# A change to a kernel

A Trainium2 kernel in raw Bass. Each change is traced through the code before it is run; then its result is given, and at the end why.

## The inputs

The reference program's inputs, by name, type and shape:

~~~text
x: float32 [32, 128, 256]
ctx_1024: float32 [32, 128, 256]
mask_BxS2_ik0: int32 [32, 128]
g_xattn: float32 [2]
g_ffn: float32 [2]
L0_xattn_W_Q: float32 [256, 256]
L0_xattn_b_Q: float32 [256]
L0_xattn_W_K: float32 [256, 256]
L0_xattn_b_K: float32 [256]
L0_xattn_W_V: float32 [256, 256]
L0_xattn_b_V: float32 [256]
L0_xattn_W_O: float32 [256, 256]
L0_xattn_b_O: float32 [256]
L0_ffn_router_w: float32 [256, 8]
L0_ffn_router_b: float32 [8]
L0_ffn_W1: float32 [8, 256, 1024]
L0_ffn_b1: float32 [8, 1024]
L0_ffn_W2: float32 [8, 1024, 256]
L0_ffn_b2: float32 [8, 256]
L1_xattn_Wq: float32 [256, 256]
L1_xattn_Wk: float32 [256, 256]
L1_xattn_Wv: float32 [256, 256]
L1_ffn_router_w: float32 [8, 256]
L1_ffn_w_gate: float32 [8, 512, 256]
L1_ffn_w_up: float32 [8, 512, 256]
L1_ffn_w_down: float32 [8, 256, 512]
~~~

## The kernel

This version passes the check below. Parts that the changes do not touch are left out, as marked.

~~~python
from contextlib import ExitStack
import numpy as np
import concourse.bass as bass
from concourse import mybir
F32 = mybir.dt.float32
F32R = mybir.dt.float32r
I32 = mybir.dt.int32
U32 = mybir.dt.uint32
ACT = mybir.ActivationFunctionType
ALU = mybir.AluOpType
AX = mybir.AxisListType
B, S, D, NH, DK = 32, 128, 256, 16, 16
T = B * S
E = 8
F0, F1 = 1024, 512
G = 4
NG = B // G
TS = 256
REG = T + TS
NT = (2 * T - E) // TS + E
ROW = D + 2
W0N = 2 * F0 + 8 * D + 8
W1N = 2 * 2 * F1 + 4 * D
EPS = 1e-5
JIT = 0.02
MAGIC = 0x5F3759DF
NEG_L, NEG_R = 320000.0, 3125.0
NPB, NPT = 3, 3
SHIFT = ((0, 0, 0, 0), (0, 0, 0, 0))
C_ID, C_UT, C_ONE, C_CAUS = 0, 128, 256, 384
C_IOTA = 512
C_REG = C_IOTA + 32
C_LT = C_REG + 32
C_TILE = C_LT + 64
C_TOK = C_TILE + NT - E
C_PAD = C_TOK + 2 * B
NC_ = C_PAD + ROW
def constants():
# ... lines 39 to 44 left out
    c[:, C_IOTA:C_IOTA + 32] = np.tile(np.arange(E), G)
    c[:, C_REG:C_REG + 32] = np.tile(np.arange(E) * REG, G)
# ... lines 47 to 55 left out
    def __init__(self, sem=None, val=None):
        self.sem, self.val, self.used = sem, val, False
class Queue:
    def __init__(self, sem):
        self.sem, self.ops = sem, []
    def __call__(self, fn, *waits):
        tok = Tok(self.sem)
        self.add(fn, waits, tok)
        return tok
    def dma(self, fn, done, *waits):
        tok = done.next()
        self.add(fn, waits, tok)
        return tok
    def add(self, fn, waits, tok):
        flat = []
        for w in waits:
            flat += [x for x in w if x is not None] if isinstance(w, (list, tuple)) else ([] if w is None else [w])
        for w in flat:
            w.used = True
        self.ops.append((fn, flat, tok))
    def number(self):
        n = 0
        for _, _, tok in self.ops:
            if tok.sem is self.sem and tok.used:
                n += 1
                tok.val = n
# ... lines 82 to 98 left out
    def __init__(self, sem):
        self.sem, self.n = sem, 0
    def next(self):
        self.n += 16
        return Tok(self.sem, self.n)
class Ring:
    def __init__(self, bufs):
        self.bufs, self.last, self.i = bufs, [[] for _ in bufs], -1
    def take(self):
        self.i = (self.i + 1) % len(self.bufs)
        was = self.last[self.i]
        self.last[self.i] = []
        return self.bufs[self.i], was, self.last[self.i]
def program(nc, A):
    ctx = ExitStack()
    with ctx:
        def sb(name, shape, dt=F32):
            return ctx.enter_context(nc.sbuf_tensor(name, shape, dt))
        def sem(name):
            return ctx.enter_context(nc.semaphore(name))
        def done(name):
            return Done(sem(name))
        xs_d = nc.dram_tensor("xs_scr", (E * REG, ROW), F32, kind="Internal").ap()
        ys_d = nc.dram_tensor("ys_scr", (2 * T, D), F32, kind="Internal").ap()
        xs1_d = nc.dram_tensor("xs1_scr", (E * REG, ROW), F32, kind="Internal").ap()
        ys1_d = nc.dram_tensor("ys1_scr", (2 * T, D), F32, kind="Internal").ap()
        cst = sb("cst", [128, NC_])
        X = sb("X", [128, B, D])
        KXR = sb("KXR", [128, 2 * 4096], F32R)
        PTR = sb("PTR", [128, 4096], F32R)
        VA = sb("VA", [128, 3, 2, NH, 17])
        WR = sb("WR", [128, 4, 2, 2, D], F32R)
        QR = sb("QR", [128, 2, 2, 2, 512], F32R)
# ... lines 132 to 134 left out
        XR = sb("XR", [128, 2, G, ROW])
        OT = sb("OT", [128, 2, 2, 2, 128], F32R)
        U4 = sb("U4", [128, 4 * ROW + 4 * D])
        MK = sb("MK", [128, 2, G, 128], F32R)
        IR = sb("IR", [128, 128], F32R)
# ... lines 140 to 142 left out
        bo = sb("bo", [128, D])
        gt = sb("gt", [128, 4])
        th = sb("th", [128, 4])
        xi = sb("xi", [128, 2, 2], I32)
        xg = sb("xg", [128, 2, 2])
        st6 = sb("st6", [128, 2, G, 6])
        mv = sb("mv", [128, 2, G, 2])
        rs = sb("rs", [128, 2, 4, G])
        rsi = sb("rsi", [128, 2, 2, G], I32)
        mx = sb("mx", [128, 4, 4])
        rec = sb("rec", [128, 2, NH])
        LG = sb("LG", [128, G, E])
        m8 = sb("m8", [128, G, 8])
        i8 = sb("i8", [128, G, 8], U32)
        i8f = sb("i8f", [128, 2, G])
        MM = sb("MM", [128, 2, G, E])
        SEL = sb("SEL", [128, G, E])
        rt = sb("rt", [128, 8, G, E])
        PX = sb("PX", [128, G, E])
        PM = sb("PM", [128, 2, G, E])
        PF = sb("PF", [128, 2, G])
        PI = sb("PI", [128, 2, 2, G], I32)
        GA = sb("GA", [128, 2, 2, B])
        CR = sb("CR", [128, B + 1, E])
# ... lines 167 to 173 left out
        KX = KXR[:, :].rearrange("p (r z m h k) -> p r z m h k", r=2, z=2, m=2, h=8)
        KXF = KXR[:, :].bitcast(F32).rearrange("p (r n) -> p r n", r=2)
        XS = QR[:, 0, :, 0, :]
        WH = KXR[:, 0:4096]
        WL = KXR[:, 4096:8192]
        HH = PTR[:, 0:2048].rearrange("p (f n) -> p f n", f=8)
        HL = PTR[:, 2048:4096].rearrange("p (f n) -> p f n", f=8)
        XT = PTR[:, 0:2048].rearrange("p (z t n) -> p z t n", z=2, t=2)
        CT = PTR[:, 2048:4096].rearrange("p (z t n) -> p z t n", z=2, t=2)
        b2s = XR[:, :, :, :].rearrange("p k g d -> p (k g d)")[:, 3 * 2 * D:4 * 2 * D].rearrange("p (r d) -> p r d", r=2)
        WS = XR[:, :, :, :].rearrange("p k g d -> p (k g d)")[:, 0:4 * 2 * D].rearrange("p (w t n) -> p w t n", w=4, t=2)
        KT = U1[:, 0:4096].bitcast(F32R).rearrange("p (r b z m k) -> p r b z m k", r=2, b=G, z=2, m=2)
        LT = U2[:, 0:1024].rearrange("p (t n) -> p t n", t=2)
        XN = U2[:, 1024:2048].rearrange("p (g d) -> p g d", g=G)
        XR2 = U2[:, 2040:4104].rearrange("p (k g d) -> p k g d", k=2, g=G)
        CX = U2[:, 2048:4096].rearrange("p (r t n) -> p r t n", r=2, t=2)
        PB = U3[:, 0:NPB * 512].rearrange("p (r h k) -> p r h k", r=NPB, h=4)
        PT = U3[:, NPB * 512:(NPB + NPT) * 512].rearrange("p (r h k) -> p r h k", r=NPT, h=4)
        MI = U3[:, 3072:3584].bitcast(I32).rearrange("p (g k) -> p g k", g=G)
        MF = U3[:, 3584:4096].rearrange("p (g k) -> p g k", g=G)
        HB = U3[:, 0:4096].rearrange("p (r f n) -> p r f n", r=2, f=8)
        YF = [u[:, i * 2048:(i + 1) * 2048].rearrange("p (k g d) -> p k g d", k=2, g=G) for u in (U1, U2, U3) for i in range(2)]
        YL = U4[:, 0:8 * D].rearrange("p (r k d) -> p r k d", r=4, k=2)
        ON = U4[:, 4 * D:6 * D].rearrange("p (r d) -> p r d", r=2)
        xt = U4[:, 0:4 * ROW].rearrange("p (r a d) -> p r a d", r=2, a=2)
        yo = U4[:, 4 * ROW:4 * ROW + 4 * D].rearrange("p (r a d) -> p r a d", r=2, a=2)
        PS = [ctx.enter_context(nc.psum_tensor(f"ps{i}", [128, 512], F32)) for i in range(8)]
# ... lines 201 to 220 left out
        def load(dst, src, d=d_w):
            tw.append(sp.dma(lambda e: e.dma_start(dst, src), d))
        xin = A["x"].rearrange("b s d -> s b d")
        t_x = {}
        def load_x(g):
            t_x[g] = sp.dma(lambda e: e.dma_start(X[:, g * G:(g + 1) * G, :], xin[:, g * G:(g + 1) * G, :]), d_x)
# ... lines 227 to 244 left out
        o_ring = Ring([PS[5]])
        def mm(out, lhsT, rhs, first, last):
            return lambda e: e.matmul(out, lhsT, rhs, start=first, stop=last)
        def halves(dst_h, dst_l, src, waits, waits_dst):
            th_ = act(lambda e: e.activation(dst_h, src, ACT.Copy), waits, waits_dst)
            return low(dst_h, dst_l, src, th_)
        def low(dst_h, dst_l, src, t_high, q=dve):
            return q(lambda e: e.tensor_tensor(dst_l, src, dst_h.bitcast(F32), ALU.subtract), t_high)
        def product(o, left, right, first, last, *waits):
            (wh, wl), (xh, xl) = left, right
            pe(mm(o, wh, xh, first, False), *waits)
            pe(mm(o, wh, xl, False, False))
            return pe(mm(o, wl, xh, False, last))
        last = {}
        def users(key):
            return last.setdefault(key, [])
        def fresh(key):
            was = last.get(key, [])
            last[key] = []
            return was
        def rsqrt_start(r, js, t_stats):
            v = rs[:, r, 0, js]
            t0 = dve(lambda e: e.tensor_scalar(v, mv[:, r, js, 1], EPS, None, ALU.add), t_stats, fresh(("rs", r, js.start)))
            t1 = dve(lambda e: e.tensor_scalar(rsi[:, r, 0, js], v.bitcast(I32), 1, None, ALU.arith_shift_right), t0)
            return dve(lambda e: e.tensor_scalar(rsi[:, r, 1, js], rsi[:, r, 0, js], -1.0, float(MAGIC), ALU.mult, ALU.add), t1)
        def rsqrt_steps(r, js, tc, n, q):
            v, y, a, b = (rs[:, r, i, js] for i in range(4))
            for k in n:
                cur = y if k else rsi[:, r, 1, js].bitcast(F32)
                ta = q(lambda e, c=cur: e.tensor_tensor(a, c, c, ALU.mult), tc)
                tb = q(lambda e: e.tensor_tensor(b, a, v, ALU.mult), ta)
                tb = q(lambda e: e.tensor_scalar(b, b, -0.5, 1.5, ALU.mult, ALU.add), tb)
                tc = q(lambda e, c=cur: e.tensor_tensor(y, c, b, ALU.mult), tb)
            return tc
        def attention_phase(L, t_ysc, also):
# ... lines 280 to 286 left out
            t_scat = []
            t_wq = dve(lambda e: e.tensor_scalar(WS[:, 0], WS[:, 0], -0.25, None, ALU.mult), t_wl[L])
            t_ws = []
            for i in range((4, 3)[L]):
# ... lines 291 to 293 left out
            def out_bias():
                if L == 1:
                    return
                bank, was, now = misc.take()
                tb = dve(lambda e: e.tensor_copy(ON[:, 0].rearrange("p (t n) -> p t n", t=2), bqk[:, 2, :, None].to_broadcast([128, 2, 128])), t_load)
                for t in range(2):
                    tp = pe(mm(bank[:, 0:D], ON[:, 0, t * 128:(t + 1) * 128], WS[:, 3, t], t == 0, t == 1), tb, was, t_load)
                users("xr").append(tp)
                users(("on", 0)).append(tp)
                t1 = dve(lambda e: e.tensor_tensor(bo[:, :], bo[:, :], bank[:, 0:D], ALU.add), tp)
                now.append(t1)
                t_bo.append(dve(lambda e: e.tensor_scalar(bo[:, :], bo[:, :], th[:, 0:1], None, ALU.mult), t1, t_th))
            put_off = []
            def load_y(b):
                r = b % 2
                stage[("yl", b)] = sp.dma(lambda e: e.dma_start(
                    YL[:, r], ys_d.rearrange("(k b p) d -> p b k d", k=2, p=128)[:, b]), d_yl[r],
                    t_ysc, fresh(("yl", r)))
            def add_y(b):
                r = b % 2
                t1 = (pool if b >= G else dve)(lambda e: e.tensor_tensor(YL[:, r, 0], YL[:, r, 0], YL[:, r, 1], ALU.add), stage[("yl", b)])
                t2 = dve(lambda e: e.tensor_tensor(X[:, b], X[:, b], YL[:, r, 0], ALU.add), t1)
                users(("yl", r)).append(t2)
                t_xup[("in", b)] = t2
            def load_ctx(g):
                r = g % 2
                stage[("ctx", g)] = sp.dma(lambda e: e.dma_start(
                    CX[:, r], A["ctx_t"].rearrange("(t p) n -> p t n", p=128)[:, :, g * 512:(g + 1) * 512]), d_ctx[r], fresh(("cx", r)))
                if L == 1:
                    stage[("mi", g)] = sp.dma(lambda e: e.dma_start(
                        MI[:, :, :], A["mask_BxS2_ik0"][g * G:(g + 1) * G, :].rearrange("b s -> (b s)").partition_broadcast(128)
                        .rearrange("p (b s) -> p b s", b=G)), d_mi, fresh("mi"))
            def stats1(b):
                g, j = b // G, b % G
                t1 = dve(lambda e: e.bn_stats(st6[:, 0, j], X[:, b]), t_x[g] if L == 0 else t_xup[("in", b)], fresh(("st", 0, j)))
                stage[("st1", b)] = dve(lambda e: e.bn_aggr(mv[:, 0, j], st6[:, 0, j]), t1, fresh(("mv", 0, j)))
            def scale1(g):
                stage[("rs1", g)] = rsqrt_start(0, slice(0, G), [stage[("st1", g * G + j)] for j in range(G)])
            def steps1(g, n):
                stage[("rs1", g)] = rsqrt_steps(0, slice(0, G), stage[("rs1", g)], n, pool if g else dve)
            def norm1(g):
                tl_ = []
                wx = fresh("xn")
                for j in range(G):
                    b = g * G + j
                    tl_.append(dve(lambda e, b=b, j=j: e.tensor_scalar(XN[:, j], X[:, b], mv[:, 0, j, 0:1], rs[:, 0, 1, j:j + 1], ALU.subtract, ALU.mult),
                                   stage[("rs1", g)], wx))
                    users(("mv", 0, j)).append(tl_[-1])
                users(("rs", 0, 0)).extend(tl_)
                t_ln1[g] = tl_
            def mask(g):
                if L == 0:
                    return
                r = g % 2
                ta = pool(lambda e: e.tensor_scalar(MF, MI, -NEG_R, NEG_R, ALU.mult, ALU.add), stage[("mi", g)], fresh("mf"))
                users("mi").append(ta)
                ca = cst[:, None, C_CAUS:C_CAUS + 128].to_broadcast([128, G, 128])
                stage[("mk", g)] = dve(lambda e: e.tensor_tensor(MK[:, r], MF, ca, ALU.add), ta, fresh(("mk", r)))
                users("mf").append(stage[("mk", g)])
            def transposed(src, t, waits_src):
                bank, was, now = misc.take()
                for j in range(G):
                    tp = pe(lambda e, j=j: e.transpose(bank[:, j * 128:(j + 1) * 128], src[:, j, t * 128:(t + 1) * 128], ident),
                            waits_src, was, t_load)
                return bank, tp, now
            def prep_t(g, t):
                bank, tp, now = transposed(XN[:, :, :], t, t_ln1[g])
                ta = act(lambda e: e.activation(XT[:, 0, t], bank[:, :], ACT.Copy), tp, fresh("xt"))
                users("xn").append(tp)
                def rest():
                    tl_ = low(XT[:, 0, t], XT[:, 1, t], bank[:, :], ta)
                    now.append(tl_)
                    stage.setdefault(("xt", g), []).append(tl_)
                put_off.append(rest)
            def prep_ct(g):
                r = g % 2
                ta = act(lambda e: e.activation(CT[:, 0], CX[:, r], ACT.Copy), stage[("ctx", g)], fresh("ct"))
                stage[("ct", g)] = low(CT[:, 0], CT[:, 1], CX[:, r], ta, pool if g else dve)
                users(("cx", r)).append(stage[("ct", g)])
            def proj(dh, dl, w, src, m, t_src, waits_dst, bias, into):
# ... lines 374 to 379 left out
                if L == 0:
                    ta = act(lambda e: e.activation(dh, o, ACT.Identity, bias=bias[:, m:m + 1]), tp, waits_dst, t_bq)
                else:
                    ta = act(lambda e: e.activation(dh, o, ACT.Copy), tp, waits_dst)
                def rest():
                    if L == 0:
                        tl_ = dve(lambda e: e.scalar_tensor_tensor(dl, o, bias[:, m:m + 1], dh.bitcast(F32), ALU.add, ALU.subtract), ta)
                    else:
                        tl_ = low(dh, dl, o, ta)
                    now.append(tl_)
                    into.append(tl_)
                put_off.append(rest)
                return tp
            def prep_q(g, m):
                q = [QR[:, g % 2, z, m].rearrange("p (b k) -> p b k", b=G) for z in range(2)]
                tp = proj(*q, 0, XT, m, stage[("xt", g)], fresh(("qt", g % 2)), bqk[:, 0, :], t_q.setdefault(g, []))
                users("xt").append(tp)
            def prep_k(g, m):
                r = g % 2
                tp = proj(KT[:, r, :, 0, m], KT[:, r, :, 1, m], 1, CT, m, stage[("ct", g)], fresh(("kt", r)), bqk[:, 1, :],
                          stage.setdefault(("kt", g), []))
                users("ct").append(tp)
            def spread_k(b):
                g, j = b // G, b % G
                r, v = g % 2, b % 2
                w = fresh(("kx", v))
                for h in range(8):
                    hs = slice(16 * h, 16 * h + 16)
                    tk = sp.dma(lambda e, h=h, hs=hs: e.dma_start(
                        KX[hs, v, :, :, h, :].rearrange("p z m k -> p (z m) k").bitcast(F32),
                        KT[hs, r, j].rearrange("p z m k -> p (z m) k").bitcast(F32)),
                        d_k[v], stage[("kt", g)], w, t_kz)
                users(("kt", r)).append(tk)
                t_k[b] = tk
# ... lines 414 to 426 left out
            def where(i):
                b = i // 4
                return b, b // G, b % G, (i // 2) % 2, i % 2
# ... lines 430 to 444 left out
            def maxima(i):
                bank, ts, now = t_s[i]
                r = i % 4
                t_m[i] = dve(lambda e: e.tensor_reduce(mx[:, r], bank[:, :].rearrange("p (h k) -> p h k", h=4), AX.X, ALU.min),
                             ts, fresh(("mx", r)))
            def shift(i):
                if not SHIFT[L][i % 4]:
                    return
                r, pb = i % 4, i % NPB
                bank, ts, now = t_s[i]
                t_m[i] = dve(lambda e: e.tensor_tensor(PB[:, pb], bank[:, :].rearrange("p (h k) -> p h k", h=4),
                                                       mx[:, r, :, None].to_broadcast([128, 4, 128]), ALU.subtract), t_m[i], fresh(("pb", pb)))
                now.append(t_m[i])
                users(("mx", r)).append(t_m[i])
            def probs(i):
                r, pb = i % 4, i % NPB
                bank, ts, now = t_s[i]
                if SHIFT[L][i % 4]:
                    t_p[i] = act(lambda e: e.activation(PB[:, pb], PB[:, pb], ACT.Exp, scale=-1.0), t_m[i])
                    return
                wp = fresh(("pb", pb))
                for h in range(4):
                    t_p[i] = act(lambda e, h=h: e.activation(PB[:, pb, h], bank[:, h * 128:(h + 1) * 128], ACT.Exp,
                                                             bias=mx[:, r, h:h + 1], scale=-1.0), t_m[i], wp)
                now.append(t_p[i])
                users(("mx", r)).append(t_p[i])
            def turn(i):
                pb = i % NPB
                bank, was, now = pt_ring.take()
                for h in range(4):
                    tp = pe(lambda e, h=h: e.transpose(bank[:, h * 128:(h + 1) * 128], PB[:, pb, h], ident), was, t_p[i])
                users(("pb", pb)).append(tp)
                t_pt[i] = (bank, tp, now)
            def turned(i):
                pr = i % NPT
                bank, tp, now = t_pt[i]
                t_pt[i] = act(lambda e: e.activation(PT[:, pr].rearrange("p h k -> p (h k)"), bank[:, :], ACT.Copy), tp, fresh(("pt", pr)))
                now.append(t_pt[i])
# ... lines 483 to 523 left out
                def rest():
                    stage[("ot", b)] = low(oh, ol, bank[:, 0:256], ta)
                    now.append(stage[("ot", b)])
                put_off.append(rest)
            def out_proj(b):
# ... lines 529 to 536 left out
                def rest():
                    t_xup[b] = dve(lambda e: e.scalar_tensor_tensor(X[:, b], bank[:, 0:256], gate_x, X[:, b], ALU.mult, ALU.add), tp, stage[("xb", b)])
                    now.append(t_xup[b])
                put_off.append(rest)
            def stats2(b):
                j = b % G
                t1 = dve(lambda e: e.bn_stats(st6[:, 1, j], X[:, b]), t_xup[b], fresh(("st", 1, j)))
                stage[("st2", b)] = dve(lambda e: e.bn_aggr(mv[:, 1, j], st6[:, 1, j]), t1, fresh(("mv", 1, j)))
            def xr_(g):
                return (XR, "xr") if g < NG - 1 else (XR2, "xr2")
            def of(g, js):
                n = js.stop - js.start
                return slice(g * G + js.start, g * G + js.stop), n, (g, js.start)
            def scale2(g, js):
                bs, n, k = of(g, js)
                stage[("rs2", k)] = rsqrt_start(1, js, [stage[("st2", b)] for b in range(bs.start, bs.stop)])
            def steps2(g, js, n):
                k = of(g, js)[2]
                stage[("rs2", k)] = rsqrt_steps(1, js, stage[("rs2", k)], n, dve if g == NG - 1 else pool)
            def norm2(g, js):
                bs, n, k = of(g, js)
                tl_ = []
                wx = fresh(xr_(g)[1]) if js.start == 0 else []
                for j in range(js.start, js.stop):
                    tl_.append(dve(lambda e, j=j: e.tensor_scalar(
                        xr_(g)[0][:, 0, j, 0:D], X[:, g * G + j], mv[:, 1, j, 0:1], rs[:, 1, 1, j:j + 1], ALU.subtract, ALU.mult),
                        stage[("rs2", k)], wx))
                    users(("mv", 1, j)).append(tl_[-1])
                    users(("rs", 1, js.start)).append(tl_[-1])
                stage[("xr", k)] = tl_
                stage[("wx", k)] = wx
            def copy2(g, js):
                bs, n, k = of(g, js)
                tl_, wx = stage[("xr", k)], stage[("wx", k)]
                more = [act(lambda e: e.activation(xr_(g)[0][:, 1, js, 0:D], xr_(g)[0][:, 0, js, 0:D], ACT.Copy), tl_[-1], wx)]
                for z in range(2):
                    tok = cst[:, C_TOK + z * B + bs.start:C_TOK + z * B + bs.stop]
                    more.append(pool(lambda e, z=z, tok=tok: e.tensor_scalar(xr_(g)[0][:, z, js, D:D + 1].rearrange("p g o -> p (g o)"),
                                                                             tok, 1.0, None, ALU.mult), wx, t_load))
                stage[("xr1", k)] = tl_ + more
            def logits(g, js, t):
                k = of(g, js)[2]
                bank, was, now = misc.take()
                cs = slice(js.start * 128, js.stop * 128)
                for j in range(js.start, js.stop):
                    tp = pe(lambda e, j=j: e.transpose(bank[:, j * 128:(j + 1) * 128], xr_(g)[0][:, 0, j, t * 128:(t + 1) * 128], ident),
                            stage[("xr", k)], was, t_load)
                ta = act(lambda e: e.activation(LT[:, t, cs], bank[:, cs], ACT.Copy), tp, fresh("lt") if js.start == 0 else None)
                now.append(ta)
                users(xr_(g)[1]).append(tp)
                stage.setdefault(("xt2", k), []).append(ta)
            def logits2(g, js):
                bs, n, k = of(g, js)
                bank, was, now = misc.take()
# ... lines 591 to 596 left out
                def rest():
                    w = fresh("lg") if js.start == 0 else None
                    if L == 0:
                        t = dve(lambda e: e.tensor_tensor(LG[:, js], lb, rb[:, None, :].to_broadcast([128, n, E]), ALU.add), tp, w, t_load)
                    else:
                        t = dve(lambda e: e.tensor_copy(LG[:, js], lb), tp, w)
                    now.append(t)
                    stage[("lg", k)] = t
                put_off.append(rest)
            def route(g, js):
                bs, n, k = of(g, js)
                t = stage[("lg", k)]
                first_ = js.start == 0
                tm = [dve(lambda e, j=j: e.max(m8[:, j], LG[:, j]), t) for j in range(js.start, js.stop)]
                ti = [dve(lambda e, j=j: e.max_index(i8[:, j], m8[:, j], LG[:, j]), tm[j - js.start]) for j in range(js.start, js.stop)]
                tf = dve(lambda e: e.tensor_copy(i8f[:, :, js].rearrange("p k g -> p g k"), i8[:, js, 0:2]), ti)
                io = cst[:, C_IOTA:C_IOTA + n * E].rearrange("p (g e) -> p g e", g=n)
                tk = [dve(lambda e, z=z: e.tensor_tensor(MM[:, z, js], io, i8f[:, z, js, None].to_broadcast([128, n, E]), ALU.is_equal),
                          tf, fresh(("mm", z)) if first_ else None) for z in range(2)]
                stage[("sel", k)] = dve(lambda e: e.tensor_tensor(SEL[:, js], MM[:, 0, js], MM[:, 1, js], ALU.add), tk, fresh("sel") if first_ else None)
                stage[("top", k)] = tm, tk
                users("lg").extend(ti)
            def gates(g, js):
                bs, n, key = of(g, js)
                t = stage[("lg", key)]
                tm, tk = stage[("top", key)]
                v1, v2 = m8[:, js, 0], m8[:, js, 1]
                w = fresh("rt") if js.start == 0 else None
                if L == 0:
                    a = rt[:, 0, js, 0]
                    t1 = dve(lambda e: e.tensor_tensor(a, v2, v1, ALU.subtract), tm, w)
                    stage[("gt", key)] = act(lambda e: e.activation(rt[:, 1, js, 0], a, ACT.Exp), t1)
                    return
                tneg = dve(lambda e: e.tensor_scalar(rt[:, 0, js], LG[:, js], -1.0, None, ALU.mult), t, w)
                tabs = dve(lambda e: e.tensor_tensor(rt[:, 0, js], LG[:, js], rt[:, 0, js], ALU.max), tneg)
                te = []
                for k in range(2):
                    vb = m8[:, js, k:k + 1].to_broadcast([128, n, E])
                    a, f, x_ = rt[:, 1 + 3 * k, js], rt[:, 2 + 3 * k, js], rt[:, 3 + 3 * k, js]
                    ta = dve(lambda e, a=a, vb=vb: e.tensor_tensor(a, LG[:, js], vb, ALU.subtract), tm, tabs)
                    tf1 = dve(lambda e, f=f, vb=vb: e.tensor_tensor(f, rt[:, 0, js], vb, ALU.max), tabs, tm)
                    tf2 = dve(lambda e, f=f: e.tensor_scalar(f, f, -JIT, None, ALU.mult), tf1)
                    tf3 = dve(lambda e, f=f, a=a: e.tensor_tensor(f, a, f, ALU.is_ge), tf2, ta)
                    ta2 = dve(lambda e, a=a: e.tensor_scalar(a, a, 0.0, None, ALU.min), tf3)
                    te.append(act(lambda e, a=a, x_=x_: e.activation(x_, a, ACT.Exp), ta2))
                    if k == 1:
                        tq = dve(lambda e, f=f: e.scalar_tensor_tensor(f, MM[:, 0, js], 0.0, f, ALU.is_equal, ALU.mult), tf3, tk)
                    users("lg").append(ta)
                stage[("gt", key)] = te, tq
            def gates2(g, js):
                gs, n, key = of(g, js)
                if L == 0:
                    t3 = dve(lambda e: e.tensor_scalar(rt[:, 2, js, 0], rt[:, 1, js, 0], 1.0, None, ALU.add), stage[("gt", key)])
                    t4 = dve(lambda e: e.reciprocal(GA[:, 0, 0, gs], rt[:, 2, js, 0]), t3)
                    t5 = dve(lambda e: e.tensor_tensor(GA[:, 0, 1, gs], GA[:, 0, 0, gs], rt[:, 1, js, 0], ALU.mult), t4)
                    users("rt").append(t5)
                    stage[("ga", key)] = [t4, t5]
                    return
                te, tq = stage[("gt", key)]
                for k in range(2):
                    f, x_ = rt[:, 2 + 3 * k, js], rt[:, 3 + 3 * k, js]
                    tg_ = dve(lambda e, f=f, x_=x_: e.tensor_tensor(x_, x_, f, ALU.mult), te[k], tq)
                    ts_ = dve(lambda e, x_=x_, k=k: e.tensor_reduce(rt[:, 7, js, k], x_, AX.X, ALU.add), tg_)
                    tr = dve(lambda e, k=k: e.reciprocal(GA[:, 1, k, gs], rt[:, 7, js, k]), ts_)
                    users("rt").append(tr)
                    stage.setdefault(("ga", key), []).append(tr)
            def rows2(g, js):
                gs, n, key = of(g, js)
                for k in range(2):
                    stage[("xr1", key)].append(dve(lambda e, k=k: e.tensor_scalar(
                        xr_(g)[0][:, k, js, D + 1:D + 2].rearrange("p g o -> p (g o)"), GA[:, L, k, gs], th[:, 2 + L:3 + L], None, ALU.mult),
                        stage[("ga", key)], stage[("wx", key)], t_th))
            def rank(g, js):
                bs, n, k = of(g, js)
                bank, was, now = misc.take()
                sv = SEL[:, js].rearrange("p g e -> p (g e)")
                pe(mm(bank[:, 0:n * E], cst[:, C_UT:C_UT + 128], sv, True, True), was, stage[("sel", k)])
                tp = pe(mm(bank[:, 32:32 + n * E], cst[:, C_ONE:C_ONE + 128], sv, True, True))
                users("sel").append(tp)
                stage[("rk", k)] = bank, now, tp
            def rank2(g, js):
                bs, n, k = of(g, js)
                bank, now, tp = stage[("rk", k)]
                tc = t_cr[-1]
# ... lines 681 to 692 left out
                stage[("pi", k)] = dve(lambda e: e.tensor_copy(PI[:, r, :, js], PF[:, :, js]), t4, fresh(("pi", r)) if js.start == 0 else None)
            def scatter(g, js, z, j):
                r, k = g % 2, of(g, js)[2]
                ts = pool.dma(lambda e: e.indirect_dma_start(
                    xsd, bass.IndirectOffsetOnAxis(ap=PI[:, r, z, j:j + 1], axis=0), xr_(g)[0][:, z, j, :], None),
                    d_sc[r], stage[("pi", k)], stage[("xr1", k)])
                if z == 1 and j == js.stop - 1:
                    users(xr_(g)[1]).append(ts)
                    users(("pi", r)).append(ts)
                    t_scat.append(ts)
            def free_xr2():
                users("xr2").extend(fresh(("cx", 0)) + fresh(("cx", 1)) + fresh("xn"))
            t_cr = [dve(lambda e: e.memset(CR[:, 0], 0.0))]
            NU = 4 * B
            work = {}
            def at(step, fn, *a, early=False):
                work.setdefault((step, early), []).append((fn, a))
            for g in range(NG):
                s0 = 16 * (g - 1)
                at(s0 - 4, load_ctx, g)
                if L == 0 and g:
                    at(s0 - 8, load_x, g)
                at(s0 - 2, prep_ct, g)
                at(s0 + 0, prep_k, g, 0)
                at(s0 + 2, prep_k, g, 1)
                for j in range(G):
                    b = g * G + j
                    at(4 * b - 8, spread_k, b)
                    if L == 1:
                        at(s0 - 5 + j, load_y, b)
                        at(s0 - 3 + j, add_y, b)
                    at(s0 - 2 + j, stats1, b)
                at(s0 + 2, scale1, g)
                at(s0 + 2, steps1, g, (0, 1))
                at(s0 + 3, steps1, g, (2,))
                at(s0 + 5, norm1, g)
                at(s0 + 5, mask, g)
                at(s0 + 6, prep_t, g, 0)
                at(s0 + 6, prep_t, g, 1)
                at(s0 + 8, prep_q, g, 0)
                at(s0 + 10, prep_q, g, 1)
                at(s0 + 12, prep_v, g, 0)
                at(s0 + 14, prep_v, g, 1)
                for j in range(G):
                    b = g * G + j
                    at(4 * b + 6, normal, b, early=True)
                    at(4 * b + 7, turn_o, b)
                    at(4 * b + 9, out_proj, b)
                    at(4 * b + 11, stats2, b)
                parts = [slice(0, G)] if g < NG - 1 else [slice(0, G - 1), slice(G - 1, G)]
                for js in parts:
                    e0 = 16 * g + 4 * js.stop + 8
                    e1, d = (e0 + 8, (2, 4, 5)) if g < NG - 2 else (e0 + 6, (1, 2, 3))
                    at(e0, scale2, g, js)
                    at(e0, steps2, g, js, (0, 1))
                    at(e0 + 1, steps2, g, js, (2,))
                    at(e0 + 3, norm2, g, js)
                    at(e0 + 4, copy2, g, js)
                    at(e0 + 4, logits, g, js, 0)
                    at(e0 + 5, logits, g, js, 1)
                    at(e1, logits2, g, js)
                    at(e1 + d[0], route, g, js)
                    at(e1 + d[0], gates, g, js)
                    at(e1 + d[1], rank, g, js)
                    at(e1 + d[1], gates2, g, js)
                    at(e1 + d[2], rows2, g, js)
                    at(e1 + d[2], rank2, g, js)
                    for n, (z, j) in enumerate([(z, j) for z in range(2) for j in range(js.start, js.stop)]):
                        at(e1 + d[2] + n // 2, scatter, g, js, z, j)
            at(16 * (NG - 1), free_xr2)
            at(1, out_bias)
            for step, fn in also:
                at(step, fn)
            first, end = min(k[0] for k in work), max(k[0] for k in work)
            def on(fn, i):
                if 0 <= i < NU:
                    fn(i)
# ... lines 770 to 785 left out
        def pad_rows(L, t_cr):
            xsd = (xs_d, xs1_d)[L]
            t17 = dve(lambda e: e.tensor_tensor(tl[:, 3], CR[:, B], cst[:, C_REG:C_REG + E], ALU.add), t_cr)
            t18 = dve(lambda e: e.tensor_copy(pdi[:, :], tl[:, 3]), t17)
            pad = cst[:, C_PAD:C_PAD + ROW]
            def pads(x, q):
                def put(e):
                    v = e.value_load(pdi[0:1, x:x + 1], min_val=0, max_val=E * REG - TS)
                    return e.dma_start(xsd[bass.ds(v, TS), :].rearrange("(a p) d -> p a d", a=2),
                                       pad[:, None, :].to_broadcast([128, 2, ROW]))
                return q.dma(put, d_pad[x], t18, t_load)
            return pads
# ... lines 798 to 819 left out
        def moe_phase(L):
            xsd, ysd = (xs_d, xs1_d)[L], (ys_d, ys1_d)[L]
            WB = [U1, U2]
            WN = (W0N, W1N)[L]
            wsrc = A[("wpack0", "wpack1")[L]]
            NF = (8, 4)[L]
# ... lines 826 to 832 left out
            NQ, FW = O2 // (F0, F1)[L], (F0, F1)[L] // 2
            dn = [(x, x + NF * D // 2) for x in (O2, O2 + NF * D // 2)]
            def fetch(i, t_tl, *waits):
                r = i % 2
                def w(e):
                    v = i if i < E else e.value_load(tvi[0:1, 0, i - E:i - E + 1], min_val=0, max_val=E - 1)
                    return e.dma_start(WB[r][:, 0:WN], wsrc[bass.ds(v, 1)].rearrange("e p n -> p (e n)"))
                t_wt[i] = [sp.dma(w, d_fw[r], t_tl if i >= E else None, fresh(("w", r)), *waits)]
            def fetch_x(i, t_tl, *waits):
                r = i % 2
                def xl(e):
                    v = i * REG if i < E else e.value_load(tvi[0:1, 1, i - E:i - E + 1], min_val=0, max_val=E * REG - TS)
                    return e.dma_start(xt[:, r], xsd[bass.ds(v, TS), :].rearrange("(a p) d -> p a d", a=2))
                t_xl[i] = sp.dma(xl, d_fx[r], t_tl if i >= E else None, fresh(("xtile", r)), *waits)
            def fetch_b2(i, t_tl, *waits):
                r = i % 2
                def w2(e):
                    v = i if i < E else e.value_load(tvi[0:1, 0, i - E:i - E + 1], min_val=0, max_val=E - 1)
                    return e.dma_start(b2s[:, r], A["L0_ffn_b2"][bass.ds(v, 1)].rearrange("e n -> (e n)").partition_broadcast(128))
                if L == 0:
                    t_b2[i] = sp.dma(w2, d_b2[r], t_tl if i >= E else None, fresh(("b2", r)), *waits)
            def split(i, part, waits):
                def of(w):
                    if part in up:
                        return w[:, 0:O2].rearrange("p (q f) -> p q f", q=NQ)[:, :, part * FW:(part + 1) * FW]
                    return w[:, part[0]:part[1]]
                src, wh, wl = of(WB[i % 2]), of(WH), of(WL)
                th_ = act(lambda e: e.activation(wh, src, ACT.Copy), t_wt[i], waits)
                q = pool if part in (up[0], dn[1]) else dve
                tl_ = q(lambda e: e.tensor_tensor(wl, src, wh.bitcast(F32), ALU.subtract), th_)
                users(("w", i % 2)).append(tl_)
                return tl_
# ... lines 865 to 879 left out
            def up_parts(i, z, t, f):
                r = i % 2
                c = z * 2 * F1 + t * (F0, F1)[L] + f * 128
                return ((WH[:, c:c + 128], WL[:, c:c + 128]),
                        (XS[:, 0, t * 256:t * 256 + 256], XS[:, 1, t * 256:t * 256 + 256]))
# ... lines 885 to 923 left out
            def parts_of_h(r, f, t_h):
                w = t_down.get("last", t_first.get("hh"))
                th_ = dve(lambda e: e.tensor_copy(HH[:, f:f + 2], HB[:, r, f:f + 2]), t_h, w)
                tl_ = dve(lambda e: e.tensor_tensor(HL[:, f:f + 2], HB[:, r, f:f + 2], HH[:, f:f + 2].bitcast(F32), ALU.subtract), th_)
                users(("hb", r)).append(tl_)
                return tl_
# ... lines 930 to 962 left out
            def first_weights():
                fetch(0, None, fresh(("kt", 0)), fresh(("kt", 1)))
            def first_split(n):
                if n == 0:
                    t_first["kx"] = fresh(("kx", 0)) + fresh(("kx", 1))
                t_first.setdefault(parts[n][0], []).append(split(0, parts[n][1], t_first["kx"]))
# ... lines 969 to 998 left out
                    def half_way():
                        if i + 1 < NT:
                            t_up[i + 1].append(split(i + 1, 0, t_hid[i][0]))
# ... lines 1002 to 1017 left out
        def everything(*qs):
            out = []
            for q in qs:
                for _, _, tok in reversed(q.ops):
                    if tok.sem is q.sem:
                        out.append(tok)
                        break
            return out
# ... lines 1026 to 1031 left out
        for key in (("cx", 0), ("cx", 1), "mi", "mf", "lt", "xn", "xt", "ct", ("on", 0), ("on", 1), ("qt", 0), ("qt", 1), ("kt", 0), ("kt", 1), *(("pb", i) for i in range(NPB)), *(("pt", i) for i in range(NPT))):
# ... lines 1033 to 1063 left out
        def _(e):
            sp.play(e)
        @block.gpsimd
        def _(e):
            pool.play(e)
        @block.scalar
        def _(e):
            act.play(e)
            e.wait_ge(d_out.sem, d_out.n)
        @block.vector
        def _(e):
            dve.play(e)
        @block.tensor
        def _(e):
            pe.play(e)
def kernel(**inputs):
# ... lines 1080 to 1084 left out
    def rows(w):
        e, k, n = w.shape
        return w.reshape(e, k // 128, 128, n).transpose(0, 2, 1, 3).reshape(e, 128, -1)
    def flip(w):
        return w.transpose(0, 2, 1)
# ... lines 1090 to 1105 left out
    for n, a in data.items():
        a = _np.ascontiguousarray(a)
        arrays[f"in_{n}"] = a
        aps[n] = nc.dram_tensor(f"in_{n}", a.shape, _mybir.dt.from_np(a.dtype), kind="ExternalInput").ap()
    aps["out"] = nc.dram_tensor("out_0", (B, S, D), _mybir.dt.float32, kind="ExternalOutput").ap()
# ... lines 1111 to 1114 left out
~~~

## The check

Each version is built for the chip and then run in the instruction-level simulator with its race detector on. The run must end, and the outputs must be finite and agree with the reference within bounds. A version can fail by a data race, a semaphore race, a deadlock, NaN or inf, wrong values, a read of memory that it has not written, or a refusal by the build. The simulator fills memory that was never written with NaN and refuses most reads of bytes that still belong to an earlier tile. The race detector takes semaphore waits and drains, with what follows from them, as order. Queue order serves between TensorE's matmuls and transposes, except in the row-tile case below; on another engine it does not order a compute instruction's write after an earlier compute instruction's read, whatever the distance. It also counts as data races, when nothing orders them, two engines on one PSUM bank and 32-partition quadrant, reads included; two matmuls from different row tiles of one tiling mode into one bank and quadrant; and two Pool instructions in which different Q7 cores both read or both write the same 16 partitions, the cores being counted from each operand's start partition. A wait on an engine's compute instruction covers its earlier compute instructions. Most reads of SBUF or PSUM bytes last written under another tensor's name are refused, padding included.

## Change 1, to the kernel above

~~~diff
--- before.py
+++ after.py
@@ -146,7 +146,7 @@
         xi = sb("xi", [128, 2, 2], I32)
         xg = sb("xg", [128, 2, 2])
         st6 = sb("st6", [128, 2, G, 6])
-        mv = sb("mv", [128, 2, G, 2])
+        mv = sb("mv", [128, 3, G, 2])
         rs = sb("rs", [128, 2, 4, G])
         rsi = sb("rsi", [128, 2, 2, G], I32)
         mx = sb("mx", [128, 4, 4])
@@ -262,9 +262,9 @@
             was = last.get(key, [])
             last[key] = []
             return was
-        def rsqrt_start(r, js, t_stats):
+        def rsqrt_start(r, m, js, t_stats):
             v = rs[:, r, 0, js]
-            t0 = dve(lambda e: e.tensor_scalar(v, mv[:, r, js, 1], EPS, None, ALU.add), t_stats, fresh(("rs", r, js.start)))
+            t0 = dve(lambda e: e.tensor_scalar(v, mv[:, m, js, 1], EPS, None, ALU.add), t_stats, fresh(("rs", r, js.start)))
             t1 = dve(lambda e: e.tensor_scalar(rsi[:, r, 0, js], v.bitcast(I32), 1, None, ALU.arith_shift_right), t0)
             return dve(lambda e: e.tensor_scalar(rsi[:, r, 1, js], rsi[:, r, 0, js], -1.0, float(MAGIC), ALU.mult, ALU.add), t1)
         def rsqrt_steps(r, js, tc, n, q):
@@ -328,7 +328,7 @@
                 t1 = dve(lambda e: e.bn_stats(st6[:, 0, j], X[:, b]), t_x[g] if L == 0 else t_xup[("in", b)], fresh(("st", 0, j)))
                 stage[("st1", b)] = dve(lambda e: e.bn_aggr(mv[:, 0, j], st6[:, 0, j]), t1, fresh(("mv", 0, j)))
             def scale1(g):
-                stage[("rs1", g)] = rsqrt_start(0, slice(0, G), [stage[("st1", g * G + j)] for j in range(G)])
+                stage[("rs1", g)] = rsqrt_start(0, 0, slice(0, G), [stage[("st1", g * G + j)] for j in range(G)])
             def steps1(g, n):
                 stage[("rs1", g)] = rsqrt_steps(0, slice(0, G), stage[("rs1", g)], n, pool if g else dve)
             def norm1(g):
@@ -337,7 +337,7 @@
                 for j in range(G):
                     b = g * G + j
                     tl_.append(dve(lambda e, b=b, j=j: e.tensor_scalar(XN[:, j], X[:, b], mv[:, 0, j, 0:1], rs[:, 0, 1, j:j + 1], ALU.subtract, ALU.mult),
-                                   stage[("rs1", g)], wx))
+                                   stage[("rs1", g)], stage[("st1", g * G + j)], wx))
                     users(("mv", 0, j)).append(tl_[-1])
                 users(("rs", 0, 0)).extend(tl_)
                 t_ln1[g] = tl_
@@ -541,7 +541,7 @@
             def stats2(b):
                 j = b % G
                 t1 = dve(lambda e: e.bn_stats(st6[:, 1, j], X[:, b]), t_xup[b], fresh(("st", 1, j)))
-                stage[("st2", b)] = dve(lambda e: e.bn_aggr(mv[:, 1, j], st6[:, 1, j]), t1, fresh(("mv", 1, j)))
+                stage[("st2", b)] = dve(lambda e: e.bn_aggr(mv[:, 1 + b // G % 2, j], st6[:, 1, j]), t1, fresh(("mv", 1 + b // G % 2, j)))
             def xr_(g):
                 return (XR, "xr") if g < NG - 1 else (XR2, "xr2")
             def of(g, js):
@@ -549,7 +549,7 @@
                 return slice(g * G + js.start, g * G + js.stop), n, (g, js.start)
             def scale2(g, js):
                 bs, n, k = of(g, js)
-                stage[("rs2", k)] = rsqrt_start(1, js, [stage[("st2", b)] for b in range(bs.start, bs.stop)])
+                stage[("rs2", k)] = rsqrt_start(1, 1 + g % 2, js, [stage[("st2", b)] for b in range(bs.start, bs.stop)])
             def steps2(g, js, n):
                 k = of(g, js)[2]
                 stage[("rs2", k)] = rsqrt_steps(1, js, stage[("rs2", k)], n, dve if g == NG - 1 else pool)
@@ -559,9 +559,9 @@
                 wx = fresh(xr_(g)[1]) if js.start == 0 else []
                 for j in range(js.start, js.stop):
                     tl_.append(dve(lambda e, j=j: e.tensor_scalar(
-                        xr_(g)[0][:, 0, j, 0:D], X[:, g * G + j], mv[:, 1, j, 0:1], rs[:, 1, 1, j:j + 1], ALU.subtract, ALU.mult),
-                        stage[("rs2", k)], wx))
-                    users(("mv", 1, j)).append(tl_[-1])
+                        xr_(g)[0][:, 0, j, 0:D], X[:, g * G + j], mv[:, 1 + g % 2, j, 0:1], rs[:, 1, 1, j:j + 1], ALU.subtract, ALU.mult),
+                        stage[("rs2", k)], stage[("st2", g * G + j)], wx))
+                    users(("mv", 1 + g % 2, j)).append(tl_[-1])
                     users(("rs", 1, js.start)).append(tl_[-1])
                 stage[("xr", k)] = tl_
                 stage[("wx", k)] = wx
@@ -616,33 +616,40 @@
                 stage[("sel", k)] = dve(lambda e: e.tensor_tensor(SEL[:, js], MM[:, 0, js], MM[:, 1, js], ALU.add), tk, fresh("sel") if first_ else None)
                 stage[("top", k)] = tm, tk
                 users("lg").extend(ti)
-            def gates(g, js):
+            def gates(g, js, k):
                 bs, n, key = of(g, js)
                 t = stage[("lg", key)]
                 tm, tk = stage[("top", key)]
-                v1, v2 = m8[:, js, 0], m8[:, js, 1]
-                w = fresh("rt") if js.start == 0 else None
                 if L == 0:
-                    a = rt[:, 0, js, 0]
-                    t1 = dve(lambda e: e.tensor_tensor(a, v2, v1, ALU.subtract), tm, w)
-                    stage[("gt", key)] = act(lambda e: e.activation(rt[:, 1, js, 0], a, ACT.Exp), t1)
+                    if k == 0:
+                        a = rt[:, 0, js, 0]
+                        t1 = dve(lambda e: e.tensor_tensor(a, m8[:, js, 1], m8[:, js, 0], ALU.subtract), tm, fresh("rt") if js.start == 0 else None)
+                        stage[("gr", key)] = t1
                     return
-                tneg = dve(lambda e: e.tensor_scalar(rt[:, 0, js], LG[:, js], -1.0, None, ALU.mult), t, w)
-                tabs = dve(lambda e: e.tensor_tensor(rt[:, 0, js], LG[:, js], rt[:, 0, js], ALU.max), tneg)
-                te = []
-                for k in range(2):
-                    vb = m8[:, js, k:k + 1].to_broadcast([128, n, E])
-                    a, f, x_ = rt[:, 1 + 3 * k, js], rt[:, 2 + 3 * k, js], rt[:, 3 + 3 * k, js]
-                    ta = dve(lambda e, a=a, vb=vb: e.tensor_tensor(a, LG[:, js], vb, ALU.subtract), tm, tabs)
-                    tf1 = dve(lambda e, f=f, vb=vb: e.tensor_tensor(f, rt[:, 0, js], vb, ALU.max), tabs, tm)
-                    tf2 = dve(lambda e, f=f: e.tensor_scalar(f, f, -JIT, None, ALU.mult), tf1)
-                    tf3 = dve(lambda e, f=f, a=a: e.tensor_tensor(f, a, f, ALU.is_ge), tf2, ta)
-                    ta2 = dve(lambda e, a=a: e.tensor_scalar(a, a, 0.0, None, ALU.min), tf3)
-                    te.append(act(lambda e, a=a, x_=x_: e.activation(x_, a, ACT.Exp), ta2))
-                    if k == 1:
-                        tq = dve(lambda e, f=f: e.scalar_tensor_tensor(f, MM[:, 0, js], 0.0, f, ALU.is_equal, ALU.mult), tf3, tk)
-                    users("lg").append(ta)
-                stage[("gt", key)] = te, tq
+                if k == 0:
+                    tneg = dve(lambda e: e.tensor_scalar(rt[:, 0, js], LG[:, js], -1.0, None, ALU.mult), t, fresh("rt") if js.start == 0 else None)
+                    stage[("abs", key)] = dve(lambda e: e.tensor_tensor(rt[:, 0, js], LG[:, js], rt[:, 0, js], ALU.max), tneg)
+                tabs = stage[("abs", key)]
+                vb = m8[:, js, k:k + 1].to_broadcast([128, n, E])
+                a, f = rt[:, 1 + 3 * k, js], rt[:, 2 + 3 * k, js]
+                ta = dve(lambda e: e.tensor_tensor(a, LG[:, js], vb, ALU.subtract), tm, tabs)
+                tf1 = dve(lambda e: e.tensor_tensor(f, rt[:, 0, js], vb, ALU.max), tabs, tm)
+                tf2 = dve(lambda e: e.tensor_scalar(f, f, -JIT, None, ALU.mult), tf1)
+                tf3 = dve(lambda e: e.tensor_tensor(f, a, f, ALU.is_ge), tf2, ta)
+                if k == 1:
+                    tf3 = dve(lambda e: e.scalar_tensor_tensor(f, MM[:, 0, js], 0.0, f, ALU.is_equal, ALU.mult), tf3, tk)
+                    users(("mm", 0)).append(tf3)
+                ta2 = dve(lambda e: e.tensor_scalar(a, a, 0.0, None, ALU.min), tf3)
+                users("lg").append(ta)
+                stage.setdefault(("gr", key), []).append((ta2, tf3))
+            def gates_exp(g, js):
+                key = of(g, js)[2]
+                if L == 0:
+                    stage[("gt", key)] = act(lambda e: e.activation(rt[:, 1, js, 0], rt[:, 0, js, 0], ACT.Exp), stage[("gr", key)])
+                    return
+                stage[("gt", key)] = [
+                    (act(lambda e, k=k: e.activation(rt[:, 3 + 3 * k, js], rt[:, 1 + 3 * k, js], ACT.Exp), ta2), tf3)
+                    for k, (ta2, tf3) in enumerate(stage[("gr", key)])]
             def gates2(g, js):
                 gs, n, key = of(g, js)
                 if L == 0:
@@ -652,10 +659,9 @@
                     users("rt").append(t5)
                     stage[("ga", key)] = [t4, t5]
                     return
-                te, tq = stage[("gt", key)]
                 for k in range(2):
                     f, x_ = rt[:, 2 + 3 * k, js], rt[:, 3 + 3 * k, js]
-                    tg_ = dve(lambda e, f=f, x_=x_: e.tensor_tensor(x_, x_, f, ALU.mult), te[k], tq)
+                    tg_ = dve(lambda e, f=f, x_=x_: e.tensor_tensor(x_, x_, f, ALU.mult), *stage[("gt", key)][k])
                     ts_ = dve(lambda e, x_=x_, k=k: e.tensor_reduce(rt[:, 7, js, k], x_, AX.X, ALU.add), tg_)
                     tr = dve(lambda e, k=k: e.reciprocal(GA[:, 1, k, gs], rt[:, 7, js, k]), ts_)
                     users("rt").append(tr)
@@ -726,7 +732,7 @@
                 at(s0 + 2, steps1, g, (0, 1))
                 at(s0 + 3, steps1, g, (2,))
                 at(s0 + 5, norm1, g)
-                at(s0 + 5, mask, g)
+                at(s0 + 8, mask, g)
                 at(s0 + 6, prep_t, g, 0)
                 at(s0 + 6, prep_t, g, 1)
                 at(s0 + 8, prep_q, g, 0)
@@ -742,23 +748,26 @@
                 parts = [slice(0, G)] if g < NG - 1 else [slice(0, G - 1), slice(G - 1, G)]
                 for js in parts:
                     e0 = 16 * g + 4 * js.stop + 8
-                    e1, d = (e0 + 8, (2, 4, 5)) if g < NG - 2 else (e0 + 6, (1, 2, 3))
+                    d = (4, 5, 6, 8, 10, 11, 13, 14, 16, 11, 12) if g < NG - 2 else (3, 4, 5, 6, 7, 7, 7, 7, 8, 8, 9)
                     at(e0, scale2, g, js)
                     at(e0, steps2, g, js, (0, 1))
                     at(e0 + 1, steps2, g, js, (2,))
-                    at(e0 + 3, norm2, g, js)
-                    at(e0 + 4, copy2, g, js)
-                    at(e0 + 4, logits, g, js, 0)
-                    at(e0 + 5, logits, g, js, 1)
-                    at(e1, logits2, g, js)
-                    at(e1 + d[0], route, g, js)
-                    at(e1 + d[0], gates, g, js)
-                    at(e1 + d[1], rank, g, js)
-                    at(e1 + d[1], gates2, g, js)
-                    at(e1 + d[2], rows2, g, js)
-                    at(e1 + d[2], rank2, g, js)
+                    at(e0 + d[0], norm2, g, js)
+                    at(e0 + d[1], copy2, g, js)
+                    at(e0 + d[1], logits, g, js, 0)
+                    at(e0 + d[2], logits, g, js, 1)
+                    at(e0 + d[3], logits2, g, js)
+                    at(e0 + d[4], route, g, js)
+                    at(e0 + d[5], gates, g, js, 0)
+                    at(e0 + d[6], gates, g, js, 1)
+                    at(e0 + d[9], rank, g, js)
+                    at(e0 + d[7], gates_exp, g, js)
+                    at(e0 + d[8], gates2, g, js)
+                    at(e0 + d[10], rank2, g, js)
+                    e1 = e0 + max(d[8], d[10])
+                    at(e1, rows2, g, js)
                     for n, (z, j) in enumerate([(z, j) for z in range(2) for j in range(js.start, js.stop)]):
-                        at(e1 + d[2] + n // 2, scatter, g, js, z, j)
+                        at(e1 + n // 2, scatter, g, js, z, j)
             at(16 * (NG - 1), free_xr2)
             at(1, out_bias)
             for step, fn in also:
~~~

### Trace

1. Hunks in order.
 - `mv` gains a third slot: 128 x 3 x 4 x 2 fp32.
 - `rsqrt_start` gains `m`, the `mv` slot, apart from `r`, the `rs` slot.
 - `scale1` passes 0, 0; `norm1` also waits `st1`.
 - `stats2`, `scale2` and `norm2` use `mv` slot `1 + g % 2`, with the key to match; `norm2` also waits `st2`.
 - `gates` is cut into `gates(k)` and `gates_exp`. The token from `MM[:, 0]` now goes to `users(("mm", 0))`. `gates2` unpacks a pair.
 - `mask` moves from `s0 + 5` to `s0 + 8`.
 - The route chain gets a new table `d`; `rows2` and the scatters start at `max(d[8], d[10])`.
 - Space: `mv` grows by 32 bytes per partition; the total cannot be formed from the printed lines.

2. `mv` slots. Is the slot formula the same on every side? `1 + b // G % 2` parses as 1 + ((b // G) % 2). For b=0..3 that is 1, for b=4..7 it is 2, for b=28..31 (g=7) it is 2. `scale2` passes `1 + g % 2` and `norm2` reads the same: 1, 2, ..., 2. Every byte read is written first by `bn_aggr` of the same b, and `norm2` waits it by `stage[("st2", g * G + j)]`.

3. Is the slot rewritten too early? `norm2(g)` runs at e0+4 = 16g+28, but `stats2` of the next group's j=0 runs at 4(4g+4)+11 = 16g+27, one step sooner. With one slot that would destroy the mean. With two, it goes to the other slot. Reuse comes with g+2 at 16g+43, where `fresh(("mv", 1 + b // G % 2, j))` holds the `norm2(g)` token. The variance read in `rsqrt_start` is an earlier Vector instruction, so that wait covers it.

4. `st6[:, 1, j]` still has one slot and no users. `bn_aggr` of b=4g+3 is at 16g+23; `scale2(g)` at 16g+24 makes Vector wait all four `st2` tokens, and the next `bn_stats` write is at 16g+27. For g=7, the write at 123 follows the wait at 120.

5. `rs` slot 1: `scale2(g)` at 16g+24, `norm2` at 16g+28, next `scale2` at 16g+40 with `fresh(("rs", 1, 0))` holding the norm tokens. For g=7's second part the key ("rs", 1, 3) holds none of group 6's norms, yet Vector already waited group 6's norms at step 132 for the first part. The write at 136 is behind that wait.

6. `XR` reuse. Steady state: e1 = e0+16, eight scatters at e1 + n//2, so e0+16..e0+19; `norm2(g+1)` is at e0+20. The join is tighter: g=5 has e0=104, scatters at 120..123, and g=6 (short table) has e0=120, `norm2` at 123. Does the norm take `fresh("xr")` before the last scatter is listed? Both are in the list for step 123; `at` appends in the order of the g loop, so `scatter(5, ..., 1, 3)` stands before `norm2(6)`. `users(xr_(g)[1]).append(ts)` is then already there. The play order of the list is left out, but the list itself is printed in that order.

7. Within a group: `rank2` at e0+12 sets `pi` before the scatters at e0+16. `gates2` and `rows2` share step e0+16, with `gates2` registered first and `rows2` before the scatter, so `stage[("xr1", key)]` is complete when read. In the short table `rows2`, `rank2` and the first scatters are at e0+9, in that order. The short offsets work out to the same steps as before (3, 4, 5, 6, 7, 8, 9), with the gates split inside step 7.

8. `gates(k)`, L=1. k=0: `tneg` waits the logits and `fresh("rt")`; `tabs` is kept in `stage[("abs", key)]`, and k=1 two steps later reads it. The buffers are rt 1,2 for k=0 and 4,5 for k=1. The lambdas capture a, f and vb of their own call, so no late binding. For k=1, `tf3` becomes the masked product, and `ta2` waits it; that product waited the `is_ge`, so rewriting `a` follows its read. `gr` gets (ta2, tf3), two entries by step e0+13; `gates_exp` at e0+14 enumerates both with `k=k` bound.

9. `gates2`: `*stage[("gt", key)][k]` yields the exp token and tf3. rt[3] and rt[6] are written by the exp first. `users("rt")` gets both `tr` tokens at e0+16, and the next `fresh("rt")` is at e0+27. The exp's own write over the previous group's x_ is ordered through `ta2`, behind `tneg`'s wait. L=0: k=0 stores one token, k=1 returns, and the exp waits it. The exp there lies on `t3`'s path, so `t5` covers it.

10. Could `m8` be overwritten while `tf1` still reads it? The new `e.max` waits only the LG write, which waits the last `ta`, and `tf1` is issued after `ta`. But `tf2` waits `tf1` on the same queue, so everything Vector starts later comes after it. In L=0, `t3` waits the exp, which waits `t1`, the reader.

11. `MM` and `LG`. `MM[:, 0]` is read at e0+13, after `rank2` at e0+12; the new user entry reaches `fresh(("mm", 0))` in the next route at e0+26. LG is rewritten at e0+25, with the `ta` of both k listed by e0+13. `i8f` readers are waited by the SEL add.

12. `mask(g)` at s0+8. MI is reloaded by `load_ctx(g + 1)` at s0+12, after `users("mi").append(ta)`. MK's reader is in `scores`, left out; its Q input is first produced at s0+8 and s0+10, so the mask token exists before both Q halves do. For g=0 this is step -8, after the load at -20. Pool gets steps2 and then the mask in step 8 mod 16, Vector likewise, so no crossed waits.

13. PSUM ring `misc`. `rank` takes a bank at e0+11 (3 mod 16) and `rank2` lists its read at step 4. Step 3 also runs `turn_o` of the next group, registered later, possibly one more take. The ring's size is left out; `prep_t` takes two banks in one step with deferred reads, which points to at least two. Then the second take lands on another bank, and the next, `out_proj` at step 5, follows `rank2`. For g=7 the first part's rank at 140 has one logits take before `rank2` at 141, exactly as in the old table. Logits moved to 13 and 14 mod 16, meeting `out_proj` and `prep_v` one each, where the old steps 12 and 13 met the same two. The flush of `put_off` is left out.

14. `LT` is written at e0+5 and e0+6 and read at e0+8; the next write, at e0+21, takes `fresh("lt")`. `logits2`'s deferred copy has two steps before route (one in the short table, as before). `PI` alternates by g % 2: rewritten at e0+44, last read at e0+19.

15. Deadlock: tokens are waited only after the call that makes them, all queues being filled in one program order, so no cycle arises. New operands are SBUF views on Vector and Scalar, as shapes before; nothing new reaches PSUM.

16. Weighing: no printed line leads to a fault. The riskiest access is `norm2(g)` reading `mv` after the next group's `stats2`, closed by `mv[:, 1 + b // G % 2, j]` with its key; second is `XR` at step 123, closed by registration order. The remaining doubt is the unseen `misc` ring, where a fault would be a data race. The forecast is a pass.

Verdict before the run: it passes the check (chance of passing: 88 in 100).

### Result

The version passed the check.

## Why change 1 passed

A near version failed with a data race:

~~~text
RaceCondition: Single-core race (core 0)
READ(mv) without proper synchronization with prior op WRITE(mv) which is DVE instruction #153, but this READ is only synchronized with DVE instructions through #152.
Prior Instruction I-10351 : DVE BNStatsAggregate wait:S[s_dve]>=152 out=[dt.float32@mv_set+8:[[16, 128], [1, 2]]] in=[dt.float32@st6_set+24:[[48, 128], [1, 6]]]  update:S[s_dve]++1
[cut]
~~~

From that version to this one (the hunks that bear on the fault; one other is left out):

~~~diff
--- before.py
+++ after.py
@@ -147,5 +147,5 @@
         xg = sb("xg", [128, 2, 2])
         st6 = sb("st6", [128, 2, G, 6])
-        mv = sb("mv", [128, 2, G, 2])
+        mv = sb("mv", [128, 3, G, 2])
         rs = sb("rs", [128, 2, 4, G])
         rsi = sb("rsi", [128, 2, 2, G], I32)
@@ -263,7 +263,7 @@
             last[key] = []
             return was
-        def rsqrt_start(r, js, t_stats):
+        def rsqrt_start(r, m, js, t_stats):
             v = rs[:, r, 0, js]
-            t0 = dve(lambda e: e.tensor_scalar(v, mv[:, r, js, 1], EPS, None, ALU.add), t_stats, fresh(("rs", r, js.start)))
+            t0 = dve(lambda e: e.tensor_scalar(v, mv[:, m, js, 1], EPS, None, ALU.add), t_stats, fresh(("rs", r, js.start)))
             t1 = dve(lambda e: e.tensor_scalar(rsi[:, r, 0, js], v.bitcast(I32), 1, None, ALU.arith_shift_right), t0)
             return dve(lambda e: e.tensor_scalar(rsi[:, r, 1, js], rsi[:, r, 0, js], -1.0, float(MAGIC), ALU.mult, ALU.add), t1)
@@ -542,5 +542,5 @@
                 j = b % G
                 t1 = dve(lambda e: e.bn_stats(st6[:, 1, j], X[:, b]), t_xup[b], fresh(("st", 1, j)))
-                stage[("st2", b)] = dve(lambda e: e.bn_aggr(mv[:, 1, j], st6[:, 1, j]), t1, fresh(("mv", 1, j)))
+                stage[("st2", b)] = dve(lambda e: e.bn_aggr(mv[:, 1 + b // G % 2, j], st6[:, 1, j]), t1, fresh(("mv", 1 + b // G % 2, j)))
             def xr_(g):
                 return (XR, "xr") if g < NG - 1 else (XR2, "xr2")
@@ -550,5 +550,5 @@
             def scale2(g, js):
                 bs, n, k = of(g, js)
-                stage[("rs2", k)] = rsqrt_start(1, js, [stage[("st2", b)] for b in range(bs.start, bs.stop)])
+                stage[("rs2", k)] = rsqrt_start(1, 1 + g % 2, js, [stage[("st2", b)] for b in range(bs.start, bs.stop)])
             def steps2(g, js, n):
                 k = of(g, js)[2]
@@ -560,7 +560,7 @@
                 for j in range(js.start, js.stop):
                     tl_.append(dve(lambda e, j=j: e.tensor_scalar(
-                        xr_(g)[0][:, 0, j, 0:D], X[:, g * G + j], mv[:, 1, j, 0:1], rs[:, 1, 1, j:j + 1], ALU.subtract, ALU.mult),
+                        xr_(g)[0][:, 0, j, 0:D], X[:, g * G + j], mv[:, 1 + g % 2, j, 0:1], rs[:, 1, 1, j:j + 1], ALU.subtract, ALU.mult),
                         stage[("rs2", k)], stage[("st2", g * G + j)], wx))
-                    users(("mv", 1, j)).append(tl_[-1])
+                    users(("mv", 1 + g % 2, j)).append(tl_[-1])
                     users(("rs", 1, js.start)).append(tl_[-1])
                 stage[("xr", k)] = tl_
~~~

The easiest place to break is the mean in `mv`. For g below NG - 2, `norm2(g)` now runs at e0+4 = 16g+28, while `stats2` of the next group's j=0 runs at 16g+27 and writes the same j. What keeps it right is the slot `1 + b // G % 2` in the `bn_aggr` output, with the same formula in its `fresh` key, in `scale2` and in `norm2`. Reuse comes two groups later, at 16g+43, and then `fresh` holds the `norm2(g)` token.

The near version kept one slot for all groups. Its message shows a BNStatsAggregate into `mv_set+8` from `st6_set+24`. Counted in elements, both are slot 1, j=0, so the write comes from `stats2`. That write is #153. The read is ordered only through #152, the value this very write waited for. The reader is not named; likely it is `norm2(0)` after `stats2(4)`, since it waits only its own group's `stats2` token. `fresh(("mv", 1, j))` cannot help, because the late reader has not yet entered its token.

The rule comes from the code and the message: with no drain between, a compute instruction's token orders a writer only if it, or the token of a later compute instruction of that engine, is waited for, directly or through an instruction that waited for it. A wait on #153 alone would still have given the next group's mean. In the passing kernel before the change, `norm2` at e0+3 shared the step with that `stats2` and was registered first.

On a chip. No chip run of this version is shown, and a pass in the simulator leaves that open.

The trace in hindsight. The forecast was right. Step 3 decided it: 16g+28 against 16g+27, with "With one slot that would destroy the mean", which the near run bears out as a race.

Step 7 is false in one place: "`rows2`, `rank2` and the first scatters are at e0+9, in that order". The code registers `rank2` first, then `rows2`, then the scatters; the scatter still follows both.

Step 13 rested on the unseen size of `misc` and on left-out users, and guessed "at least two" banks; step 6 left the play order to the left-out lines, and step 12 the reader of `MK` to `scores`. The pass settles these for this version under the simulator.

To carry over. When a consumer is scheduled later, compare its step with the next group's producer of the same slot, and check that slot, reuse key and reader all use one formula. A `fresh` key cannot protect a compute reader when neither it, nor a later compute instruction of its engine, nor an instruction that waited for either has yet been entered.
